# A change to a kernel

A Trainium2 kernel in Tile for eight cores. Each change is traced through the code before it is run; then its result is given, and at the end why.

## The reference

~~~python
import numpy as np
import jax
import jax.numpy as jnp
def _softmax(x, axis=-1):
    return jax.nn.softmax(x, axis=axis)
def _gelu(x):
    return jax.nn.gelu(x, approximate=True)
def _silu(x):
    return jax.nn.silu(x)
def _sigmoid(x):
    return jax.nn.sigmoid(x)
def _layernorm(x, axis=-1, eps=1e-05):
    m = jnp.mean(x, axis=axis, keepdims=True)
    v = jnp.var(x, axis=axis, keepdims=True)
    return (x - m) / jnp.sqrt(v + eps)
def _scatter_add(tgt, idx, src, axis=0):
    return tgt.at[idx].add(src)
def _segment_sum(src, seg, n):
    return jax.ops.segment_sum(src, seg, n)
kernel_name = 'mk_flamingo_gated_d1_seqx_r4_c4e83a'
def setup_float32(seed: int=0):
    np.random.seed(seed)
    _w = jnp.asarray
    def _rec_inputs():
        import jax
        import jax.numpy as jnp
        _rk = jax.random.key(0)
        x = 7.22e-05 + 1 * jax.random.normal(jax.random.fold_in(_rk, 1), (8, 512, 256), jnp.float32)
        _lenS = 512 - jax.random.randint(jax.random.fold_in(_rk, 7), (8,), 0, max(1, 512 // 4) + 1, jnp.int32)
        _lenS2 = 512 - jax.random.randint(jax.random.fold_in(_rk, 8), (8,), 0, max(1, 512 // 4) + 1, jnp.int32)
        _ctx_1024P = jax.random.normal(jax.random.fold_in(_rk, 11), (8, 16, 256), jnp.float32)
        _ctx_1024c = jax.random.dirichlet(jax.random.fold_in(_rk, 511), 0.3 * jnp.ones((16,), jnp.float32), (8, 512))
        _ctx_1024t = jnp.einsum('bsk,bkd->bsd', _ctx_1024c, _ctx_1024P)
        _ctx_1024t = _ctx_1024t * jax.lax.rsqrt(jnp.mean(jnp.square(_ctx_1024t)) + 1e-12) * 0.953939
        ctx_1024 = 4.13588e-05 + 0.999923 * (_ctx_1024t + 0.3 * jax.random.normal(jax.random.fold_in(_rk, 611), (8, 512, 256), jnp.float32))
        _g = jax.random.normal(jax.random.fold_in(_rk, 9001), (2, 1), jnp.float32)
        _g = jnp.sign(_g) * jnp.maximum(jnp.abs(_g), 1.0) + (_g == 0) * 1.0
        g_xattn = _g[0]
        g_ffn = _g[1]
        return (x, ctx_1024, g_xattn, g_ffn)
    x, ctx_1024, g_xattn, g_ffn = _rec_inputs()
    def _L0_xattn_setup():
        import jax, jax.numpy as jnp
        import numpy as np
        D_EMB = 256
        N_HEADS = 16
        D_K = D_EMB // N_HEADS
        B, L = (4, 512)
        key = jax.random.key(0)
        kx, kc, kq, kk, kv, ko = jax.random.split(key, 6)
        bound = float(np.sqrt(3.0 / D_EMB))
        uni = lambda k: jax.random.uniform(k, (D_EMB, D_EMB), jnp.float32, -bound, bound)
        return {'x': jax.random.normal(kx, (B, L, D_EMB), jnp.float32), 'context': jax.random.normal(kc, (B, L, D_EMB), jnp.float32), 'Wq': uni(kq), 'Wk': uni(kk), 'Wv': uni(kv), 'Wo': uni(ko)}
    _L0_xattn_all = _L0_xattn_setup()
    _L0_xattn_in = {k: v for k, v in _L0_xattn_all.items() if k in ('Wq', 'Wk', 'Wv', 'Wo')}
    del _L0_xattn_all
    def _L0_ffn_setup():
        import jax, jax.numpy as jnp
        import numpy as np
        H = 256
        I = 256
        E = 8
        key = jax.random.key(0)
        ks = jax.random.split(key, 8)
        s = 0.02
        x = jax.random.normal(ks[0], (4, 512, H), dtype=jnp.float32)
        Wg = jax.random.normal(ks[1], (H, E), dtype=jnp.float32) * s
        bg = jnp.zeros((E,), dtype=jnp.float32)
        W1 = jax.random.normal(ks[2], (E, H, I), dtype=jnp.float32) * s
        b1 = jnp.zeros((E, I), dtype=jnp.float32)
        W2 = jax.random.normal(ks[3], (E, I, H), dtype=jnp.float32) * s
        b2 = jnp.zeros((E, H), dtype=jnp.float32)
        return {'x': x, 'Wg': Wg, 'bg': bg, 'W1': W1, 'b1': b1, 'W2': W2, 'b2': b2}
    _L0_ffn_all = _L0_ffn_setup()
    _L0_ffn_in = {k: v for k, v in _L0_ffn_all.items() if k in ('Wg', 'bg', 'W1', 'b1', 'W2', 'b2')}
    del _L0_ffn_all
    return {'x': x, 'ctx_1024': ctx_1024, 'g_xattn': g_xattn, 'g_ffn': g_ffn, 'L0_xattn_Wq': _L0_xattn_in['Wq'], 'L0_xattn_Wk': _L0_xattn_in['Wk'], 'L0_xattn_Wv': _L0_xattn_in['Wv'], 'L0_xattn_Wo': _L0_xattn_in['Wo'], 'L0_ffn_Wg': _L0_ffn_in['Wg'], 'L0_ffn_bg': _L0_ffn_in['bg'], 'L0_ffn_W1': _L0_ffn_in['W1'], 'L0_ffn_b1': _L0_ffn_in['b1'], 'L0_ffn_W2': _L0_ffn_in['W2'], 'L0_ffn_b2': _L0_ffn_in['b2']}
def reference_float32(x, ctx_1024, g_xattn, g_ffn, L0_xattn_Wq, L0_xattn_Wk, L0_xattn_Wv, L0_xattn_Wo, L0_ffn_Wg, L0_ffn_bg, L0_ffn_W1, L0_ffn_b1, L0_ffn_W2, L0_ffn_b2):
    import jax
    import jax.numpy as jnp
    def _L0_xattn_ref(x, context, Wq, Wk, Wv, Wo):
        import jax, jax.numpy as jnp
        import numpy as np
        D_EMB = 256
        N_HEADS = 16
        D_K = D_EMB // N_HEADS
        B, L = (4, 512)
        b, length, d = x.shape
        Q = (x @ Wq.T).reshape(b, length, N_HEADS, D_K).swapaxes(-2, -1)
        K = (context @ Wk.T).reshape(b, length, N_HEADS, D_K).swapaxes(-2, -1)
        V = (context @ Wv.T).reshape(b, length, N_HEADS, D_K).swapaxes(-2, -1)
        qk = jnp.einsum('blih,bljh->blij', Q, K) / jnp.sqrt(jnp.asarray(D_K, x.dtype))
        attn = jax.nn.softmax(qk, axis=-1)
        valued = jnp.einsum('blij,bljh->blih', attn, V)
        concat = valued.swapaxes(-2, -1).reshape(b, length, d)
        return concat @ Wo.T
    def _L0_ffn_ref(x, Wg, bg, W1, b1, W2, b2):
        import jax, jax.numpy as jnp
        import numpy as np
        H = 256
        I = 256
        E = 8
        B, S, Hd = x.shape
        xf = x.reshape(-1, Hd)
        logits = xf @ Wg + bg
        gates = jax.nn.softmax(logits, axis=-1)
        idx = jnp.argmax(gates, axis=-1)
        h = jax.nn.gelu(jnp.einsum('th,ehi->tei', xf, W1) + b1, approximate=False)
        y = jnp.einsum('tei,eih->teh', h, W2) + b2
        out = jnp.take_along_axis(y, idx[:, None, None], axis=1)[:, 0, :]
        return out.reshape(B, S, Hd)
    x = x + jnp.tanh(g_xattn[0]) * _L0_xattn_ref(_layernorm(x, axis=-1), ctx_1024, L0_xattn_Wq, L0_xattn_Wk, L0_xattn_Wv, L0_xattn_Wo)
    x = x + jnp.tanh(g_ffn[0]) * _L0_ffn_ref(_layernorm(x, axis=-1), L0_ffn_Wg, L0_ffn_bg, L0_ffn_W1, L0_ffn_b1, L0_ffn_W2, L0_ffn_b2)
    return x
_drawn_inputs = setup_float32
def setup_float32(seed=0):
    import zlib
    import numpy as np
    out = dict(_drawn_inputs(seed))
    spreads = {'L0_ffn_bg': (0.0, 0.1), 'L0_ffn_b1': (0.0, 0.493), 'L0_ffn_b2': (0.0, 0.1)}
    factors = {}
    for name, (base, spread) in spreads.items():
        noise = np.random.default_rng([zlib.crc32(name.encode()), seed]).standard_normal(out[name].shape)
        drawn = base * np.exp(spread * noise) if base else spread * noise
        out[name] = jnp.asarray(drawn.astype(out[name].dtype))
    for name, factor in factors.items():
        out[name] = (out[name] * factor).astype(out[name].dtype)
    return out
def setup_inputs():
    return {k: jnp.asarray(v).astype(jnp.bfloat16) for k, v in setup_float32(0).items()}
def reference(**inputs):
    out = reference_float32(**{k: v.astype(jnp.float32) for k, v in inputs.items()})
    return jax.tree.map(lambda v: v.astype(jnp.bfloat16), out)
~~~

## The kernel

This version passes the check below. Lines that stand in the diff are not repeated here, as marked.

~~~python
from concourse import bass, mybir
from concourse.masks import make_identity
BF = mybir.dt.bfloat16
F32 = mybir.dt.float32
U32 = mybir.dt.uint32
# ... lines 6 to 226 stand in the diff
~~~

## The check

Each version is built for the chip and then run in the instruction-level simulator with its race detector on. The run must end, and the outputs must be finite and agree with the reference within bounds. A version can fail by a data race, a semaphore race, a deadlock, NaN or inf, wrong values, a read of memory that it has not written, or a refusal by the build. The simulator fills memory that was never written with NaN and refuses most reads of bytes that still belong to an earlier tile. Tile gives a tile its slot at its first write; tiles of one tag take their slots in the order in which the code first writes them, while other ready work may be reordered; a deadlock over slots is found when the kernel is built.

## Change 1, to the kernel above

~~~diff
--- before.py
+++ after.py
@@ -6,221 +6,409 @@
 ACT = mybir.ActivationFunctionType
 ALU = mybir.AluOpType
 AX = mybir.AxisListType
+ET = mybir.EngineType
 NT = 4
 G8 = [list(range(8))]
+PSUM_BUFS = {"tr": 1, "mm": 3, "z": 2, "x1": 2}
+LAG = 200
+TILE_PRIO = 4000
 def input_shard_spec():
     b = ("core_a", "core_b", "hbm")
     return {"x": (b, None, None), "ctx_1024": (b, None, None)}
+class Plan:
+    def __init__(self):
+        self.ops = {}
+    def add(self, name, eng, dur, deps, emit, alloc=None, free=(), tile=0, tab=None, after=0.0, bonus=0):
+        self.ops[name] = dict(
+            name=name, eng=eng, dur=dur, deps=list(deps), emit=emit, alloc=alloc, free=list(free),
+            tile=tile, tab=tab, after=after, bonus=bonus)
+    def schedule(self):
+        ops = self.ops
+        users = {n: [] for n in ops}
+        for o in ops.values():
+            for d in o["deps"]:
+                users[d].append(o["name"])
+        cp = {}
+        def path(n):
+            if n not in cp:
+                cp[n] = ops[n]["dur"] + max((path(u) + LAG for u in users[n]), default=0)
+            return cp[n]
+        for n in ops:
+            path(n)
+        prio = {n: cp[n] + (NT - o["tile"]) * TILE_PRIO + o["bonus"] for n, o in ops.items()}
+        end, start = {}, {}
+        free_at = {}
+        slots = {t: [0.0] * b for t, b in PSUM_BUFS.items()}
+        held = {}
+        table = None
+        todo = set(ops)
+        while todo:
+            best = None
+            for n in todo:
+                o = ops[n]
+                if any(d not in end for d in o["deps"]):
+                    continue
+                if o["alloc"] and not slots[o["alloc"][0]]:
+                    continue
+                t = max(free_at.get(o["eng"], 0.0), o["after"])
+                for d in o["deps"]:
+                    t = max(t, end[d] + (60 if ops[d]["eng"] == o["eng"] else LAG))
+                if o["alloc"]:
+                    t = max(t, min(slots[o["alloc"][0]]) + LAG)
+                key = (t - min(prio[n], 1e9) * 0.0, -prio[n])
+                if best is None or (t < best[0] - 1e-9) or (abs(t - best[0]) < 1e-9 and prio[n] > best[2]):
+                    best = (t, n, prio[n])
+            assert best, sorted(todo)
+            t, n, _ = best
+            o = ops[n]
+            for m in todo:
+                q = ops[m]
+                if q["eng"] != o["eng"] or prio[m] <= prio[n] or any(d not in end for d in q["deps"]):
+                    continue
+                if q["alloc"] and not slots[q["alloc"][0]]:
+                    continue
+                tm = max(free_at.get(q["eng"], 0.0), q["after"])
+                for d in q["deps"]:
+                    tm = max(tm, end[d] + (60 if ops[d]["eng"] == q["eng"] else LAG))
+                if q["alloc"]:
+                    tm = max(tm, min(slots[q["alloc"][0]]) + LAG)
+                if tm < t + min(o["dur"], 300) and prio[m] > prio[n]:
+                    if tm <= t + 150:
+                        n, t = m, tm
+                        o = ops[n]
+            dur = o["dur"]
+            if o["tab"] and o["tab"] != table:
+                dur += 1283
+                table = o["tab"]
+            if o["alloc"]:
+                tag, key = o["alloc"]
+                s = slots[tag]
+                s.remove(min(s))
+                held[key] = tag
+            start[n], end[n] = t, t + dur
+            free_at[o["eng"]] = t + dur
+            for key in o["free"]:
+                slots[held.pop(key)].append(end[n])
+            todo.remove(n)
+        self.start, self.end = start, end
+        return sorted(ops, key=lambda n: (start[n], end[n]))
+    def emit(self):
+        for n in self.schedule():
+            self.ops[n]["emit"]()
 def kernel(tc, ins, outs):
     nc = tc.nc
-    out = outs[0]
     with (
         tc.tile_pool(name="const", bufs=1) as cp,
-        tc.tile_pool(name="work", bufs=2) as wp,
-        tc.tile_pool(name="big", bufs=2) as bp,
-        tc.tile_pool(name="tr", bufs=2, space=bass.MemoryType.PSUM) as ptr,
-        tc.tile_pool(name="mm", bufs=4, space=bass.MemoryType.PSUM) as pmm,
-        tc.tile_pool(name="acc", bufs=2, space=bass.MemoryType.PSUM) as pacc,
+        tc.tile_pool(name="tr", bufs=PSUM_BUFS["tr"], space=bass.MemoryType.PSUM) as ptr,
+        tc.tile_pool(name="mm", bufs=PSUM_BUFS["mm"], space=bass.MemoryType.PSUM) as pmm,
+        tc.tile_pool(name="z", bufs=PSUM_BUFS["z"], space=bass.MemoryType.PSUM) as pz,
+        tc.tile_pool(name="x1", bufs=PSUM_BUFS["x1"], space=bass.MemoryType.PSUM) as px,
     ):
         every = [cp.tile([128, 8, 256], BF, name=f"every{t}") for t in range(NT)]
         with tc.collective(replica_groups=G8, shared_outs=[e[:] for e in every], sems=NT) as cc:
-            body(tc, nc, ins, out, cp, wp, bp, ptr, pmm, pacc, every, cc)
-def body(tc, nc, ins, out, cp, wp, bp, ptr, pmm, pacc, every, cc):
-    x_sb = cp.tile([128, NT, 256], BF, name="x_sb")
-    c_sb = cp.tile([128, NT, 256], BF, name="c_sb")
-    wn = {}
-    nc.sync.dma_start(out=x_sb[:], in_=ins["x"][0].rearrange("(p t) d -> p t d", t=NT))
-    nc.scalar.dma_start(out=c_sb[:], in_=ins["ctx_1024"][0].rearrange("(p t) d -> p t d", t=NT))
-    for i, w in enumerate(("Wq", "Wk", "Wv", "Wo")):
-        wn[w] = cp.tile([128, 2, 256], BF, name=f"n{w}")
-        eng = nc.sync if i % 2 == 0 else nc.scalar
-        eng.dma_start(out=wn[w][:], in_=ins["L0_xattn_" + w].rearrange("(c p) d -> p c d", p=128))
-    gx = cp.tile([128, 1], BF, name="gx")
-    gf = cp.tile([128, 1], BF, name="gf")
-    nc.gpsimd.dma_start(out=gx[:], in_=ins["g_xattn"][:].partition_broadcast(128))
-    nc.gpsimd.dma_start(out=gf[:], in_=ins["g_ffn"][:].partition_broadcast(128))
-    wg = cp.tile([128, 2, 8], BF, name="wg")
-    nc.sync.dma_start(out=wg[:], in_=ins["L0_ffn_Wg"].rearrange("(k p) e -> p k e", p=128))
-    bg = cp.tile([1, 8], BF, name="bg")
-    nc.scalar.dma_start(out=bg[:], in_=ins["L0_ffn_bg"][:].unsqueeze(0))
-    b1 = cp.tile([8, 256], BF, name="b1")
-    nc.sync.dma_start(out=b1[:], in_=ins["L0_ffn_b1"][:, :])
-    b2 = cp.tile([8, 256], BF, name="b2")
-    nc.scalar.dma_start(out=b2[:], in_=ins["L0_ffn_b2"][:, :])
-    w1 = cp.tile([128, 16, 256], BF, name="w1")
-    w2 = cp.tile([128, 16, 256], BF, name="w2")
-    nc.sync.dma_start(out=w1[:], in_=ins["L0_ffn_W1"].rearrange("e (k p) i -> p (e k) i", p=128))
-    nc.scalar.dma_start(out=w2[:], in_=ins["L0_ffn_W2"].rearrange("e (k p) i -> p (e k) i", p=128))
-    ident = cp.tile([128, 128], BF, name="ident")
-    make_identity(nc, ident[:])
-    ones = cp.tile([1, 128], BF, name="ones")
-    nc.gpsimd.memset(ones[:], 1.0)
-    iota8 = cp.tile([128, 8], F32, name="iota8")
-    nc.gpsimd.iota(iota8[:], [[1, 8]], base=0, channel_multiplier=0, allow_small_or_imprecise_dtypes=True)
-    tgx = cp.tile([128, 1], F32, name="tgx")
-    tgf = cp.tile([128, 1], F32, name="tgf")
-    nc.scalar.activation(tgx[:], gx[:], ACT.Tanh)
-    nc.scalar.activation(tgf[:], gf[:], ACT.Tanh)
-    mhalf = cp.tile([128, 1], F32, name="mhalf")
-    nc.gpsimd.memset(mhalf[:], -0.5)
-    wqkT = cp.tile([128, 2, 512], BF, name="wqkT")
-    wvT = cp.tile([128, 2, 256], BF, name="wvT")
-    woT = cp.tile([128, 2, 256], BF, name="woT")
+            with tc.manual_schedule(engines={ET.PE, ET.Activation, ET.DVE, ET.Pool, ET.SP}):
+                body(tc, nc, ins, outs[0], cp, dict(tr=ptr, mm=pmm, z=pz, x1=px), every, cc)
+def body(tc, nc, ins, out, cp, psum, every, cc):
+    P = Plan()
+    S = {}
+    def sb(name, shape, dt=BF):
+        S[name] = cp.tile(shape, dt, name=name)
+        return S[name]
+    def ps(tag, key, shape, dt=F32):
+        S[key] = psum[tag].tile(shape, dt, tag=tag, name=key)
+        return S[key]
+    V, A, PE, G = nc.vector, nc.scalar, nc.tensor, nc.gpsimd
+    x_sb = sb("x_sb", [128, NT, 256])
+    c_sb = sb("c_sb", [128, NT, 256])
+    xs = ins["x"][0].rearrange("(p t) d -> p t d", t=NT)
+    cs = ins["ctx_1024"][0].rearrange("(p t) d -> p t d", t=NT)
+    wn = {w: sb("n" + w, [128, 2, 256]) for w in ("Wq", "Wk", "Wv", "Wo")}
+    gx, gf = sb("gx", [128, 1]), sb("gf", [128, 1])
+    wg = sb("wg", [128, 2, 8])
+    bg = sb("bg", [1, 8])
+    b1 = sb("b1", [4, 4, 128])
+    b2 = sb("b2", [8, 256])
+    w1 = sb("w1", [128, 16, 256])
+    w2 = sb("w2", [128, 16, 256])
+    ident = sb("ident", [128, 128])
+    ones = sb("ones", [1, 128])
+    delta = sb("delta", [4, 4, 128])
+    iota8 = sb("iota8", [128, 8], F32)
+    mhalf = sb("mhalf", [128, 1], F32)
+    warm = sb("warm", [128, 512])
+    wqkT = sb("wqkT", [128, 2, 512])
+    wvT = sb("wvT", [128, 2, 256])
+    woT = sb("woT", [128, 2, 256])
+    tgx, tgf = sb("tgx", [128, 1], F32), sb("tgf", [128, 1], F32)
+    b2s = sb("b2s", [8, 256])
+    def wnat(w):
+        return ins["L0_xattn_" + w].rearrange("(c p) d -> p c d", p=128)
+    def dma(name, eng, dst, src, at):
+        e = {"sp": nc.sync, "act": nc.scalar, "pool": nc.gpsimd}[eng]
+        P.add(name, "dma_" + eng, 50, [], lambda: e.dma_start(out=dst, in_=src), bonus=1e6 - at)
+        P.add(name + ".in", "virt_" + name, 0, [name], lambda: None, after=at)
+    dma("d.x0", "sp", x_sb[:, 0, :], xs[:, 0, :], 2600)
+    dma("d.wq", "act", wn["Wq"][:], wnat("Wq"), 3000)
+    dma("d.c0", "sp", c_sb[:, 0, :], cs[:, 0, :], 3200)
+    dma("d.wk", "act", wn["Wk"][:], wnat("Wk"), 3600)
+    dma("d.wv", "sp", wn["Wv"][:], wnat("Wv"), 4000)
+    dma("d.x", "act", x_sb[:, 1:NT, :], xs[:, 1:NT, :], 4600)
+    dma("d.c", "sp", c_sb[:, 1:NT, :], cs[:, 1:NT, :], 5200)
+    dma("d.gx", "act", gx[:], ins["g_xattn"][:].partition_broadcast(128), 5250)
+    dma("d.wo", "sp", wn["Wo"][:], wnat("Wo"), 5600)
+    dma("d.gf", "act", gf[:], ins["g_ffn"][:].partition_broadcast(128), 5700)
+    dma("d.wg", "sp", wg[:], ins["L0_ffn_Wg"].rearrange("(k p) e -> p k e", p=128), 5900)
+    dma("d.bg", "act", bg[:], ins["L0_ffn_bg"][:].unsqueeze(0), 6000)
+    dma("d.b1", "sp", b1[:], ins["L0_ffn_b1"].rearrange("(b e) (c i) -> (e c) b i", b=4, c=2), 6100)
+    dma("d.b2", "sp", b2[:], ins["L0_ffn_b2"][:, :], 6200)
+    dma("d.w1", "sp", w1[:], ins["L0_ffn_W1"].rearrange("e (k p) i -> p (e k) i", p=128), 9500)
+    dma("d.w2", "sp", w2[:], ins["L0_ffn_W2"].rearrange("e (k p) i -> p (e k) i", p=128), 12700)
+    P.add("c.warm", "dve", 150, [], lambda: V.memset(warm[:], 0.0), bonus=1e6)
+    P.add("c.ident", "pool", 600, [], lambda: make_identity(nc, ident[:]), bonus=1e6)
+    def c_delta():
+        G.memset(delta[:], 1.0)
+        G.affine_select(out=delta[:], in_=delta[:], pattern=[[-1, 4], [0, 128]], compare_op=ALU.is_equal,
+                        fill=0.0, base=0, channel_multiplier=1)
+    P.add("c.delta", "pool", 700, ["c.ident"], c_delta)
+    P.add("c.misc", "pool", 200, ["c.ident"], lambda: (
+        G.memset(mhalf[:], -0.5), G.memset(ones[:], 1.0),
+        G.iota(iota8[:], [[1, 8]], base=0, channel_multiplier=0, allow_small_or_imprecise_dtypes=True)), bonus=1e5)
+    def warmup():
+        wps = ps("z", "warm_ps", [128, 512])
+        for _ in range(6):
+            PE.matmul(wps[:], lhsT=warm[:, 0:128], rhs=warm[:], start=True, stop=True)
+    P.add("c.warmup", "pe", 2400, ["c.warm"], warmup, alloc=("z", "warm_ps"), free=["warm_ps"], bonus=1e6)
+    P.add("c.tgx", "act", 100, ["d.gx.in"], lambda: A.activation(tgx[:], gx[:], ACT.Tanh), tab="exp")
+    P.add("c.tgf", "act", 100, ["d.gf.in"], lambda: A.activation(tgf[:], gf[:], ACT.Tanh), tab="exp")
+    P.add("c.b2s", "dve", 200, ["d.b2.in", "c.tgf"],
+          lambda: V.tensor_scalar(b2s[:], b2[:], tgf[0:8, :], None, op0=ALU.mult))
     for w in ("Wq", "Wk", "Wv", "Wo"):
-        for k in range(2):
-            pt = ptr.tile([128, 2, 128], BF, tag="tr")
-            for c in range(2):
-                nc.tensor.transpose(pt[:, c, :], wn[w][:, c, k * 128:(k + 1) * 128], ident[:])
+        key = "wt" + w
+        def tr(w=w, key=key):
+            pt = ps("tr", key, [128, 2, 256], BF)
+            for k in range(2):
+                for c in range(2):
+                    PE.transpose(pt[:, k, c * 128:(c + 1) * 128], wn[w][:, c, k * 128:(k + 1) * 128], ident[:])
+        P.add(key, "pe", 300, [f"d.{w.lower()}.in", "c.ident"], tr, alloc=("tr", key))
+        def ev(w=w, key=key):
+            pt = S[key]
             if w in ("Wq", "Wk"):
                 off = 0 if w == "Wq" else 256
-                dst = wqkT[:, k, off:off + 256].rearrange("p (i h) -> p h i", h=16)
-                src = pt[:].rearrange("p c (h i) -> p (c h) i", i=16)
+                dst = wqkT[:, :, off:off + 256].rearrange("p k (i h) -> p k h i", h=16)
+                src = pt[:].rearrange("p k (h i) -> p k h i", i=16)
                 if w == "Wq":
-                    nc.scalar.activation(dst, src, ACT.Copy, scale=0.25)
+                    A.activation(dst, src, ACT.Copy, scale=0.25)
                 else:
-                    nc.vector.tensor_copy(dst, src)
+                    V.tensor_copy(dst, src)
             elif w == "Wv":
-                nc.scalar.copy(wvT[:, k, :], pt[:].rearrange("p c o -> p (c o)"))
+                A.copy(wvT[:], pt[:])
             else:
-                nc.scalar.activation(woT[:, k, :], pt[:].rearrange("p c o -> p (c o)"), ACT.Copy, scale=tgx[:])
-    b2s = cp.tile([8, 256], BF, name="b2s")
-    nc.gpsimd.tensor_scalar(b2s[:], b2[:], tgf[0:8, :], None, op0=ALU.mult)
-    def rstd_of(mv):
-        r = wp.tile([128, 1], F32, tag="rstd", bufs=4)
-        ve = wp.tile([128, 1], F32, tag="ve", bufs=4)
-        nc.gpsimd.tensor_scalar(ve[:], mv[:, 1:2], 1e-5, None, op0=ALU.add)
-        nc.gpsimd.tensor_tensor(r[:], ve[:], mhalf[:], op=ALU.pow)
+                A.activation(woT[:], pt[:], ACT.Copy, scale=tgx[:])
+        P.add(key + ".e", "dve" if w == "Wk" else "act", 600 if w in ("Wk", "Wo") else 478,
+              [key] + (["c.tgx"] if w == "Wo" else []), ev, free=[key])
+    def rstd(t, tag, deps, bonus=0):
+        ve, r, mv = sb(f"ve{tag}{t}", [128, 1], F32), sb(f"r{tag}{t}", [128, 1], F32), S[f"mv{tag}{t}"]
+        P.add(f"{tag}ve{t}", "dve", 70, deps,
+              lambda: V.tensor_scalar(ve[:], mv[:, 1:2], 1e-5, None, op0=ALU.add), tile=t)
+        P.add(f"{tag}r{t}", "pool", 505, [f"{tag}ve{t}", "c.misc"],
+              lambda: G.tensor_tensor(r[:], ve[:], mhalf[:], op=ALU.pow), tile=t)
         return r
     for t in range(NT):
+        add = lambda name, eng, dur, deps, emit, t=t, **kw: P.add(f"{name}{t}", eng, dur, deps, emit, tile=t, **kw)
+        n = lambda *names, t=t: [f"{m}{t}" for m in names]
+        xd = ["d.x0.in"] if t == 0 else ["d.x.in"]
+        cd = ["d.c0.in"] if t == 0 else ["d.c.in"]
         xt = x_sb[:, t, :]
-        st = wp.tile([128, 6], F32, tag="st")
-        mv = wp.tile([128, 2], F32, tag="mv")
-        nc.vector.bn_stats(st[:], xt)
-        nc.vector.bn_aggr(mv[:], st[:])
-        r = rstd_of(mv)
-        xn = wp.tile([128, 256], BF, tag="xn")
-        nc.vector.tensor_scalar(xn[:], xt, mv[:, 0:1], r[:], op0=ALU.subtract, op1=ALU.mult)
-        pt = ptr.tile([128, 4, 128], BF, tag="tr")
-        for k in range(2):
-            nc.tensor.transpose(pt[:, k, :], xn[:, k * 128:(k + 1) * 128], ident[:])
-            nc.tensor.transpose(pt[:, 2 + k, :], c_sb[:, t, k * 128:(k + 1) * 128], ident[:])
-        xcT = wp.tile([128, 4, 128], BF, tag="xcT")
-        nc.scalar.copy(xcT[:], pt[:])
-        qk_ps = pmm.tile([128, 512], F32, tag="mm")
-        for k in range(2):
-            nc.tensor.matmul(qk_ps[:, 0:256], lhsT=xcT[:, k, :], rhs=wqkT[:, k, 0:256], start=k == 0, stop=k == 1)
-        for k in range(2):
-            nc.tensor.matmul(qk_ps[:, 256:512], lhsT=xcT[:, 2 + k, :], rhs=wqkT[:, k, 256:512], start=k == 0, stop=k == 1)
-        v_ps = pmm.tile([128, 256], F32, tag="mm")
-        for k in range(2):
-            nc.tensor.matmul(v_ps[:], lhsT=xcT[:, 2 + k, :], rhs=wvT[:, k, :], start=k == 0, stop=k == 1)
-        qk = wp.tile([128, 512], BF, tag="qk")
-        nc.scalar.copy(qk[:], qk_ps[:])
-        v = wp.tile([128, 256], BF, tag="v")
-        nc.scalar.copy(v[:], v_ps[:])
-        p1 = bp.tile([128, 16, 16, 16], BF, tag="prod")
-        q3 = qk[:, 0:256].rearrange("p (i h) -> p i h", h=16)
-        k3 = qk[:, 256:512].rearrange("p (j h) -> p j h", h=16)
-        sh = [128, 16, 16, 16]
-        nc.vector.tensor_tensor(
-            p1[:], q3.unsqueeze(2).to_broadcast(sh), k3.unsqueeze(1).to_broadcast(sh), op=ALU.mult)
-        s_ps = pmm.tile([128, 16, 16], F32, tag="mm")
-        for h in range(16):
-            nc.tensor.matmul(s_ps[:], lhsT=ident[:], rhs=p1[:, :, :, h], start=h == 0, stop=h == 15)
-        nmx = wp.tile([128, 16], BF, tag="nmx")
-        nc.vector.tensor_reduce(nmx[:], s_ps[:], axis=AX.X, op=ALU.max, negate=True)
-        nc.tensor.matmul(s_ps[:], lhsT=ident[:], rhs=nmx[:].unsqueeze(2).to_broadcast([128, 16, 16]),
-                         start=False, stop=True, skip_group_check=True)
-        e = wp.tile([128, 16, 16], BF, tag="e")
-        nc.scalar.activation(e[:], s_ps[:], ACT.Exp)
-        p2 = bp.tile([128, 16, 16, 16], BF, tag="prod")
+        st, mv = sb(f"sta{t}", [128, 6], F32), sb(f"mva{t}", [128, 2], F32)
+        xn, xT, cT = sb(f"xn{t}", [128, 256]), sb(f"xT{t}", [128, 2, 128]), sb(f"cT{t}", [128, 2, 128])
+        q, k_, v = sb(f"q{t}", [128, 256]), sb(f"k{t}", [128, 256]), sb(f"v{t}", [128, 256])
+        add("ast", "dve", 335, xd, lambda st=st, xt=xt: V.bn_stats(st[:], xt))
+        add("amv", "dve", 75, n("ast"), lambda st=st, mv=mv: V.bn_aggr(mv[:], st[:]))
+        r = rstd(t, "a", n("amv"))
+        if t == 0:
+            add("axn", "dve", 200, n("amv"), lambda xn=xn, xt=xt, mv=mv: V.tensor_scalar(
+                xn[:], xt, mv[:, 0:1], None, op0=ALU.subtract))
+        else:
+            add("axn", "dve", 256, n("amv", "ar"), lambda xn=xn, xt=xt, mv=mv, r=r: V.tensor_scalar(
+                xn[:], xt, mv[:, 0:1], r[:], op0=ALU.subtract, op1=ALU.mult))
+        def ctr(t=t):
+            pt = ps("tr", f"ctp{t}", [128, 2, 128], BF)
+            for k in range(2):
+                PE.transpose(pt[:, k, :], c_sb[:, t, k * 128:(k + 1) * 128], ident[:])
+        add("ctr", "pe", 160, cd + ["c.ident"], ctr, alloc=("tr", f"ctp{t}"))
+        add("cte", "act", 264, n("ctr"), lambda t=t, cT=cT: A.copy(cT[:], S[f"ctp{t}"][:]), free=[f"ctp{t}"])
+        def xtr(t=t, xn=xn):
+            pt = ps("tr", f"xtp{t}", [128, 2, 128], BF)
+            for k in range(2):
+                PE.transpose(pt[:, k, :], xn[:, k * 128:(k + 1) * 128], ident[:])
+        add("xtr", "pe", 160, n("axn"), xtr, alloc=("tr", f"xtp{t}"))
+        add("xte", "act", 264, n("xtr"), lambda t=t, xT=xT: A.copy(xT[:], S[f"xtp{t}"][:]), free=[f"xtp{t}"])
+        def qkmm(t=t, xT=xT, cT=cT):
+            p = ps("mm", f"qkp{t}", [128, 512])
+            for k in range(2):
+                PE.matmul(p[:, 0:256], lhsT=xT[:, k, :], rhs=wqkT[:, k, 0:256], start=k == 0, stop=k == 1)
+            for k in range(2):
+                PE.matmul(p[:, 256:512], lhsT=cT[:, k, :], rhs=wqkT[:, k, 256:512], start=False, stop=k == 1,
+                          skip_group_check=True)
+        add("qk", "pe", 440, n("xte", "cte") + ["wtWq.e", "wtWk.e"], qkmm, alloc=("mm", f"qkp{t}"))
+        if t == 0:
+            add("qe", "act", 358, n("qk", "ar"), lambda t=t, q=q, r=r: A.activation(
+                q[:], S[f"qkp{t}"][:, 0:256], ACT.Copy, scale=r[:]))
+        else:
+            add("qe", "act", 264, n("qk"), lambda t=t, q=q: A.copy(q[:], S[f"qkp{t}"][:, 0:256]))
+        add("ke", "act", 264, n("qk", "qe"), lambda t=t, k_=k_: A.copy(k_[:], S[f"qkp{t}"][:, 256:512]),
+            free=[f"qkp{t}"])
+        def vmm(t=t, cT=cT):
+            p = ps("mm", f"vp{t}", [128, 256])
+            for k in range(2):
+                PE.matmul(p[:], lhsT=cT[:, k, :], rhs=wvT[:, k, :], start=k == 0, stop=k == 1)
+        add("vm", "pe", 220, n("cte") + ["wtWv.e"], vmm, alloc=("mm", f"vp{t}"))
+        add("vev", "act", 264, n("vm"), lambda t=t, v=v: A.copy(v[:], S[f"vp{t}"][:]), free=[f"vp{t}"])
+        p1 = sb(f"p1_{t}", [128, 16, 16, 16])
+        sh = [128, 8, 16, 16]
+        q3 = q[:].rearrange("p (i h) -> p i h", h=16)
+        k3 = k_[:].rearrange("p (j h) -> p j h", h=16)
         v3 = v[:].rearrange("p (h j) -> p h j", j=16)
-        nc.vector.tensor_tensor(
-            p2[:], e[:].unsqueeze(2).to_broadcast(sh), v3.unsqueeze(1).to_broadcast(sh), op=ALU.mult)
-        val_ps = pmm.tile([128, 512], F32, tag="mm")
-        for j in range(16):
-            nc.tensor.matmul(val_ps[:, 256:272], lhsT=ident[:], rhs=e[:, :, j], start=j == 0, stop=j == 15)
-        for j in range(16):
-            nc.tensor.matmul(val_ps[:, 0:256], lhsT=ident[:], rhs=p2[:, :, :, j], start=j == 0, stop=j == 15)
-        rs = wp.tile([128, 16], F32, tag="rs")
-        nc.vector.reciprocal(rs[:], val_ps[:, 256:272])
-        vn = wp.tile([128, 256], BF, tag="vn")
-        nc.vector.tensor_tensor(
+        e = sb(f"e{t}", [128, 16, 16])
+        nmx = sb(f"nmx{t}", [128, 16])
+        p2 = sb(f"p2_{t}", [128, 16, 16, 16])
+        rs = sb(f"rs{t}", [128, 16], F32)
+        vn = sb(f"vn{t}", [128, 256])
+        for f in range(2):
+            sl = slice(f * 8, f * 8 + 8)
+            add(f"P1{f}_", "dve", 1130, n("qe", "ke"), lambda p1=p1, q3=q3, k3=k3, sl=sl: V.tensor_tensor(
+                p1[:, sl], q3[:, sl].unsqueeze(2).to_broadcast(sh), k3.unsqueeze(1).to_broadcast(sh), op=ALU.mult))
+            def smm(t=t, f=f, sl=sl, p1=p1):
+                if f == 0:
+                    ps("mm", f"sp{t}", [128, 16, 16])
+                for h in range(16):
+                    PE.matmul(S[f"sp{t}"][:, sl, :], lhsT=ident[:], rhs=p1[:, sl, :, h], start=f == 0 and h == 0,
+                              stop=h == 15, skip_group_check=True)
+            add(f"S{f}_", "pe", 900, n(f"P1{f}_") + (n("S0_") if f else []), smm,
+                alloc=("mm", f"sp{t}") if f == 0 else None)
+        add("mx", "dve", 331, n("S0_", "S1_"), lambda t=t, nmx=nmx: V.tensor_reduce(
+            nmx[:], S[f"sp{t}"][:], axis=AX.X, op=ALU.max, negate=True))
+        add("sub", "pe", 110, n("mx"), lambda t=t, nmx=nmx: PE.matmul(
+            S[f"sp{t}"][:], lhsT=ident[:], rhs=nmx[:].unsqueeze(2).to_broadcast([128, 16, 16]),
+            start=False, stop=True, skip_group_check=True))
+        add("exp", "act", 264, n("sub"), lambda t=t, e=e: A.activation(e[:], S[f"sp{t}"][:], ACT.Exp),
+            free=[f"sp{t}"], tab="exp")
+        for f in range(2):
+            sl = slice(f * 8, f * 8 + 8)
+            add(f"P2{f}_", "dve", 1130, n("exp", "vev"), lambda p2=p2, e=e, v3=v3, sl=sl: V.tensor_tensor(
+                p2[:, sl], e[:, sl].unsqueeze(2).to_broadcast(sh), v3.unsqueeze(1).to_broadcast(sh), op=ALU.mult))
+            def vlm(t=t, f=f, sl=sl, p2=p2):
+                o = S[f"vlp{t}"][:, 0:256].rearrange("p (i h) -> p i h", h=16)
+                for j in range(16):
+                    PE.matmul(o[:, sl, :], lhsT=ident[:], rhs=p2[:, sl, :, j], start=False, stop=j == 15,
+                              skip_group_check=True)
+            add(f"VL{f}_", "pe", 900, n(f"P2{f}_", "sum"), vlm)
+        def summ(t=t, e=e):
+            p = ps("mm", f"vlp{t}", [128, 512])
+            for j in range(16):
+                PE.matmul(p[:, 256:272], lhsT=ident[:], rhs=e[:, :, j], start=j == 0, stop=j == 15)
+        add("sum", "pe", 420, n("exp"), summ, alloc=("mm", f"vlp{t}"))
+        add("rs", "dve", 165, n("VL0_", "VL1_"), lambda t=t, rs=rs: V.reciprocal(rs[:], S[f"vlp{t}"][:, 256:272]))
+        add("vn", "dve", 335, n("rs"), lambda t=t, vn=vn, rs=rs: V.tensor_tensor(
             vn[:].rearrange("p (h i) -> p i h", i=16),
-            val_ps[:, 0:256].rearrange("p (i h) -> p i h", h=16),
-            rs[:].unsqueeze(2).to_broadcast([128, 16, 16]), op=ALU.mult)
-        pt = ptr.tile([128, 2, 128], BF, tag="tr")
-        for k in range(2):
-            nc.tensor.transpose(pt[:, k, :], vn[:, k * 128:(k + 1) * 128], ident[:])
-        vT = wp.tile([128, 2, 128], BF, tag="vT")
-        nc.scalar.copy(vT[:], pt[:])
-        x1 = pacc.tile([128, 256], F32, tag="x1")
-        nc.tensor.matmul(x1[:], lhsT=ident[:], rhs=xt, start=True, stop=False)
-        for k in range(2):
-            nc.tensor.matmul(x1[:], lhsT=vT[:, k, :], rhs=woT[:, k, :], start=False, stop=k == 1)
-        st = wp.tile([128, 6], F32, tag="st")
-        mv = wp.tile([128, 2], F32, tag="mv")
-        nc.vector.bn_stats(st[:], x1[:])
-        nc.vector.bn_aggr(mv[:], st[:])
-        r = rstd_of(mv)
-        xn = wp.tile([128, 256], BF, tag="xn")
-        nc.vector.tensor_scalar(xn[:], x1[:], mv[:, 0:1], r[:], op0=ALU.subtract, op1=ALU.mult)
-        pt = ptr.tile([128, 2, 128], BF, tag="tr")
-        for k in range(2):
-            nc.tensor.transpose(pt[:, k, :], xn[:, k * 128:(k + 1) * 128], ident[:])
-        xT = wp.tile([128, 2, 128], BF, tag="xT")
-        nc.scalar.copy(xT[:], pt[:])
-        lg = pmm.tile([128, 8], F32, tag="mm")
-        for k in range(2):
-            nc.tensor.matmul(lg[:], lhsT=xT[:, k, :], rhs=wg[:, k, :], start=k == 0, stop=False)
-        nc.tensor.matmul(lg[:], lhsT=ones[:], rhs=bg[:], start=False, stop=True)
-        m8 = wp.tile([128, 8], F32, tag="m8")
-        nc.vector.max(m8[:], lg[:])
-        i8 = wp.tile([128, 8], U32, tag="i8")
-        nc.vector.max_index(i8[:], m8[:], lg[:])
-        i8f = wp.tile([128, 1], F32, tag="i8f")
-        nc.vector.tensor_copy(i8f[:], i8[:, 0:1])
-        oh = wp.tile([128, 8], BF, tag="oh")
-        nc.vector.tensor_scalar(oh[:], iota8[:], i8f[:], None, op0=ALU.is_equal)
-        pt = ptr.tile([8, 128], BF, tag="tr")
-        nc.tensor.transpose(pt[:], oh[:], ident[:])
-        ohT = wp.tile([8, 128], BF, tag="ohT")
-        nc.scalar.copy(ohT[:], pt[:])
-        msk = wp.tile([128, 8, 128], BF, tag="msk")
-        for half in range(2):
-            mp = pmm.tile([128, 4, 128], F32, tag="mm")
-            for q in range(4):
-                ex = half * 4 + q
-                nc.tensor.matmul(mp[:, q, :], lhsT=oh[:, ex:ex + 1].to_broadcast([128, 128]), rhs=ident[:],
-                                 start=True, stop=True)
-            nc.scalar.copy(msk[:, half * 4:half * 4 + 4, :], mp[:])
-        sh4 = [128, 8, 2, 128]
-        xm = wp.tile(sh4, BF, tag="xm")
-        nc.vector.tensor_tensor(xm[:], xT[:].unsqueeze(1).to_broadcast(sh4),
-                                msk[:].unsqueeze(2).to_broadcast(sh4), op=ALU.mult)
-        z = pmm.tile([128, 256], F32, tag="mm")
-        nc.tensor.matmul(z[:], lhsT=ohT[:], rhs=b1[:], start=True, stop=False)
-        for ex in range(8):
-            for k in range(2):
-                nc.tensor.matmul(z[:], lhsT=xm[:, ex, k, :], rhs=w1[:, ex * 2 + k, :], start=False,
-                                 stop=ex == 7 and k == 1)
-        hg = wp.tile([128, 256], BF, tag="hg")
-        nc.scalar.activation(hg[:], z[:], ACT.Gelu)
-        pt = ptr.tile([128, 2, 128], BF, tag="tr")
-        for k in range(2):
-            nc.tensor.transpose(pt[:, k, :], hg[:, k * 128:(k + 1) * 128], ident[:])
-        hT = wp.tile([128, 2, 128], BF, tag="hT")
-        nc.scalar.activation(hT[:], pt[:], ACT.Copy, scale=tgf[:])
-        hm = wp.tile(sh4, BF, tag="hm")
-        nc.vector.tensor_tensor(hm[:], hT[:].unsqueeze(1).to_broadcast(sh4),
-                                msk[:].unsqueeze(2).to_broadcast(sh4), op=ALU.mult)
-        nc.tensor.matmul(x1[:], lhsT=ohT[:], rhs=b2s[:], start=False, stop=False, skip_group_check=True)
-        for ex in range(8):
-            for k in range(2):
-                nc.tensor.matmul(x1[:], lhsT=hm[:, ex, k, :], rhs=w2[:, ex * 2 + k, :], start=False,
-                                 stop=ex == 7 and k == 1, skip_group_check=True)
-        y = wp.tile([128, 256], BF, tag="y", bufs=4)
-        nc.scalar.copy(y[:], x1[:])
-        inc = cc.remote_dma_broadcast_einops(every[t][:], y[:], remote_sem=cc.sems[t], repeat="R p f -> S p R f")
-        cc.wait_inc(cc.sems[t], inc, acquire=[every[t][:]])
-        nc.sync.dma_start(out=out.rearrange("r (p t) d -> t p r d", t=NT)[t], in_=every[t][:])
+            S[f"vlp{t}"][:, 0:256].rearrange("p (i h) -> p i h", h=16),
+            rs[:].unsqueeze(2).to_broadcast([128, 16, 16]), op=ALU.mult), free=[f"vlp{t}"])
+        vT = sb(f"vT{t}", [128, 2, 128])
+        def vtr(t=t, vn=vn):
+            pt = ps("tr", f"vtp{t}", [128, 2, 128], BF)
+            for k in range(2):
+                PE.transpose(pt[:, k, :], vn[:, k * 128:(k + 1) * 128], ident[:])
+        add("vtr", "pe", 160, n("vn"), vtr, alloc=("tr", f"vtp{t}"))
+        add("vte", "act", 264, n("vtr"), lambda t=t, vT=vT: A.copy(vT[:], S[f"vtp{t}"][:]), free=[f"vtp{t}"])
+        def x1mm(t=t, xt=xt, vT=vT):
+            p = ps("x1", f"x1p{t}", [128, 512])
+            PE.matmul(p[:, 0:256], lhsT=ident[:], rhs=xt, start=True, stop=False)
+            for k in range(2):
+                PE.matmul(p[:, 0:256], lhsT=vT[:, k, :], rhs=woT[:, k, :], start=False, stop=k == 1)
+        add("x1m", "pe", 330, n("vte") + ["wtWo.e"], x1mm, alloc=("x1", f"x1p{t}"))
+        st2, mv2 = sb(f"stb{t}", [128, 6], F32), sb(f"mvb{t}", [128, 2], F32)
+        xn2, x2T = sb(f"xn2_{t}", [128, 256]), sb(f"x2T{t}", [128, 2, 128])
+        add("bst", "dve", 331, n("x1m"), lambda t=t, st2=st2: V.bn_stats(st2[:], S[f"x1p{t}"][:, 0:256]))
+        add("bmv", "dve", 75, n("bst"), lambda st2=st2, mv2=mv2: V.bn_aggr(mv2[:], st2[:]))
+        r2 = rstd(t, "b", n("bmv"))
+        add("bxn", "dve", 452, n("br"), lambda t=t, xn2=xn2, mv2=mv2, r2=r2: V.tensor_scalar(
+            xn2[:], S[f"x1p{t}"][:, 0:256], mv2[:, 0:1], r2[:], op0=ALU.subtract, op1=ALU.mult))
+        def btr(t=t, xn2=xn2):
+            pt = ps("tr", f"btp{t}", [128, 2, 128], BF)
+            for k in range(2):
+                PE.transpose(pt[:, k, :], xn2[:, k * 128:(k + 1) * 128], ident[:])
+        add("btr", "pe", 160, n("bxn"), btr, alloc=("tr", f"btp{t}"))
+        add("bte", "act", 264, n("btr"), lambda t=t, x2T=x2T: A.copy(x2T[:], S[f"btp{t}"][:]), free=[f"btp{t}"])
+        def lgm(t=t, x2T=x2T):
+            lg = S[f"x1p{t}"][:, 256:264]
+            for k in range(2):
+                PE.matmul(lg, lhsT=x2T[:, k, :], rhs=wg[:, k, :], start=False, stop=False, skip_group_check=True)
+            PE.matmul(lg, lhsT=ones[:], rhs=bg[:], start=False, stop=True, skip_group_check=True)
+        add("lg", "pe", 100, n("bte") + ["d.wg.in", "d.bg.in", "c.misc"], lgm)
+        m8, i8, oh = sb(f"m8{t}", [128, 8], F32), sb(f"i8{t}", [128, 8], U32), sb(f"oh{t}", [128, 8])
+        i8f = sb(f"i8f{t}", [128, 1], F32)
+        ohT = sb(f"ohT{t}", [8, 128])
+        add("m8", "dve", 130, n("lg"), lambda t=t, m8=m8: V.max(m8[:], S[f"x1p{t}"][:, 256:264]))
+        add("i8", "dve", 140, n("m8"), lambda t=t, m8=m8, i8=i8: V.max_index(i8[:], m8[:], S[f"x1p{t}"][:, 256:264]))
+        add("i8f", "dve", 130, n("i8"), lambda i8=i8, i8f=i8f: V.tensor_copy(i8f[:], i8[:, 0:1]))
+        add("oh", "dve", 133, n("i8f"), lambda i8f=i8f, oh=oh: V.tensor_scalar(
+            oh[:], iota8[:], i8f[:], None, op0=ALU.is_equal))
+        def otr(t=t, oh=oh):
+            pt = ps("tr", f"otp{t}", [8, 128], BF)
+            PE.transpose(pt[:], oh[:], ident[:])
+        add("otr", "pe", 60, n("oh"), otr, alloc=("tr", f"otp{t}"))
+        add("ote", "act", 158, n("otr"), lambda t=t, ohT=ohT: A.copy(ohT[:], S[f"otp{t}"][:]), free=[f"otp{t}"])
+        msk = sb(f"msk{t}", [128, 8, 128])
+        for hf in range(2):
+            def mm(t=t, hf=hf, oh=oh):
+                p = ps("z", f"mp{t}_{hf}", [128, 4, 128])
+                for qd in range(4):
+                    PE.matmul(p[:, qd, :], lhsT=oh[:, hf * 4 + qd:hf * 4 + qd + 1].to_broadcast([128, 128]),
+                              rhs=ident[:], start=True, stop=True)
+            add(f"M{hf}_", "pe", 220, n("oh"), mm, alloc=("z", f"mp{t}_{hf}"))
+            add(f"Me{hf}_", "act", 572, n(f"M{hf}_") + ["c.tgf"], lambda t=t, hf=hf, msk=msk: A.activation(
+                msk[:, hf * 4:hf * 4 + 4, :], S[f"mp{t}_{hf}"][:], ACT.Copy, scale=tgf[:]), free=[f"mp{t}_{hf}"])
+        g = sb(f"g{t}", [128, 8, 2, 128])
+        hm = sb(f"hm{t}", [128, 8, 2, 128])
+        for b in range(4):
+            def zm(t=t, b=b, x2T=x2T):
+                p = ps("z", f"zp{t}_{b}", [128, 4, 128])
+                PE.matmul(p[:], lhsT=b1[:, b, :], rhs=delta[:], start=True, stop=False)
+                for ec in range(4):
+                    ex, c = b * 2 + ec // 2, ec % 2
+                    for k in range(2):
+                        PE.matmul(p[:, ec, :], lhsT=w1[:, ex * 2 + k, c * 128:(c + 1) * 128], rhs=x2T[:, k, :],
+                                  start=False, stop=ec == 3 and k == 1)
+            add(f"z{b}_", "pe", 660, n("bte") + ["d.w1.in", "d.b1.in", "c.delta"], zm, alloc=("z", f"zp{t}_{b}"))
+            add(f"g{b}_", "act", 478, n(f"z{b}_"), lambda t=t, b=b, g=g: A.activation(
+                g[:, 2 * b:2 * b + 2], S[f"zp{t}_{b}"][:].rearrange("p (e c) n -> p e c n", c=2), ACT.Gelu),
+                free=[f"zp{t}_{b}"], tab="gelu")
+        add("yb", "pe", 110, n("ote") + ["c.b2s"] + n("bxn"), lambda t=t, ohT=ohT: PE.matmul(
+            S[f"x1p{t}"][:, 0:256], lhsT=ohT[:], rhs=b2s[:], start=False, stop=True, skip_group_check=True))
+        for hf in range(2):
+            sh4 = [128, 4, 2, 128]
+            es = slice(hf * 4, hf * 4 + 4)
+            add(f"hm{hf}_", "dve", 600, n(f"g{2 * hf}_", f"g{2 * hf + 1}_", f"Me{hf}_"),
+                lambda hm=hm, g=g, msk=msk, es=es: V.tensor_tensor(
+                    hm[:, es], g[:, es], msk[:, es].unsqueeze(2).to_broadcast(sh4), op=ALU.mult))
+            def ym(t=t, hf=hf, hm=hm):
+                for ex in range(hf * 4, hf * 4 + 4):
+                    for c in range(2):
+                        PE.matmul(S[f"x1p{t}"][:, 0:256], lhsT=hm[:, ex, c, :], rhs=w2[:, ex * 2 + c, :], start=False,
+                                  stop=True, skip_group_check=True)
+            add(f"y{hf}_", "pe", 880, n(f"hm{hf}_", "yb") + ["d.w2.in"], ym)
+        y = sb(f"y{t}", [128, 256])
+        add("ye", "act", 264, n("y0_", "y1_"), lambda t=t, y=y: A.copy(y[:], S[f"x1p{t}"][:, 0:256]), free=[f"x1p{t}"])
+        def send(t=t, y=y):
+            inc = cc.remote_dma_broadcast_einops(every[t][:], y[:], remote_sem=cc.sems[t], repeat="R p f -> S p R f")
+            cc.wait_inc(cc.sems[t], inc, acquire=[every[t][:]])
+        add("send", "pool", 100, n("ye"), send)
+        add("store", "dma_sp", 50, n("send"), lambda t=t: nc.sync.dma_start(
+            out=out.rearrange("r (p t) d -> t p r d", t=NT)[t], in_=every[t][:]), after=0)
+    order = ["exp0", "exp1", "exp2", "g3_0", "exp3", "g0_1"]
+    for a, b in zip(order, order[1:]):
+        if b.startswith("exp"):
+            P.ops[b]["deps"].append(a)
+    P.ops["g0_0"]["deps"].append("exp2")
+    P.ops["g0_1"]["deps"].append("exp3")
+    P.emit()
~~~

### Trace

1. Hunks in order.
- Constants: `PSUM_BUFS` (tr 1, mm 3, z 2, x1 2), `LAG`, `TILE_PRIO`, `ET`.
- Class `Plan`: a list scheduler in Python that orders closures and calls them.
- `kernel`: new PSUM pools, no rotating SBUF pools, `tc.manual_schedule` inside the collective.
- `body`: one const tile per name and per `t`; DMAs split for tile 0; `b1` as [4,4,128]; `delta`, `warm`.
- Attention: halves of P1/S and P2/VL, rstd of tile 0 moved to q.
- FFN: all experts computed transposed in `z`, masked after Gelu; logits in columns 256:264 of the x1 bank.
- End: `ye`, `send`, `store`; extra deps over `exp` and `g`.

2. Space. PSUM: 1+3+2+2 = 8 tiles. The largest are [128,512] F32 = 2048 B, one bank each, so 8 of 8 banks. SBUF: constants about 49 KiB (`every` 16 KiB, w1 and w2 16 KiB). Each `t` takes p1 and p2 16 KiB, g and hm 8 KiB, msk 2 KiB, twelve 512 B tiles 6 KiB, and small ones, near 33 KiB. Four make about 132 KiB. About 181 KiB in all, clear of the roughly 208 KiB that the Trainium skill's SBUF page gives as usable.

3. Can an op be emitted before its producer? `t = max(t, end[d] + (60 ... else LAG))` makes each start later than its deps' ends, and the list is sorted by start. So writer precedes reader wherever a dep path exists. Paths: `qk` has `wtWq.e`, `wtWk.e`; `vm` has `wtWv.e`; `x1m` has `wtWo.e`; `lg` has wg, bg and `c.misc` (ones, and iota8 for `oh` behind it); `z` has w1, b1, `c.delta`; `yb` has `c.b2s`; `y` has w2; `Me` and `c.b2s` have `c.tgf`; `qe` of tile 0 has `ar`. `bxn` reads mv2 through `br`, `bve`, `bmv`. `ident` lies behind every transpose. No reader lacks its writer.

4. Slots. Is the `free=` op the last user of its tile? qkp: `ke`, which depends on `qe`. sp: `exp`, after `sub`, after `mx`. vlp: `vn`, after `rs`, after VL0 and VL1. x1p: `ye`, after y0 and y1, each after `yb`, which is after `ote` (hence `oh`, `i8`, `m8`, `lg`) and `bxn`. mp and zp: their single ACT reader. All are last.
An alloc starts at `min(slots[...]) + LAG`, after the end of the freeing op, and every alloc is on PE with rising `free_at`. So in emitted order a slot has always been released before reuse.

5. Can the planner stick at `assert best`? tr is held only until its own evacuation. mm: sp needs q and k only; vlp needs `vev`, and `vm` is ready from `cte`, well before any `exp`. Added edges: exp1 after exp0, exp2 after exp1, exp3 after `g3_0`, `g0_0` after exp2, `g0_1` after exp3. If `zp1_0` sits in one z slot waiting for exp3, the other slot still serves `z3_0`; g1_1 to g3_1 carry no such edge. exp2 needs no z. sp3 holds one mm slot while tile 0 goes through the other two. x1: x1p2 waits for `ye0`, which needs z, tr and, through `g0_0` after exp2, mm, but no further x1 slot. No cycle. The emitted order is one topological list, so each in-order queue is consistent with it.

6. PSUM bits. `qkmm`: the first matmul with start=True clears the bank's bits; columns 256:512 use start=False, find clear bits, overwrite, then k=1 adds. `smm`: start only at f=0, h=0; S1 depends on S0, and columns 128:255 are clear at its h=0, so overwrite, then add up to h=15. `sub` adds on set bits. `summ` starts the vlp bank at 256:272; VL depends on `sum`, so columns 0:127 and 128:255 are clear and j=0 overwrites. `x1mm` starts on 0:256; `lg` at 256:264 finds clear bits. `yb` and y add onto set bits in 0:256. No later start falls in these banks while they live. The Trainium skill's PSUM page states exactly this overwrite-where-clear rule.

7. `zm`: start=True over all 512 columns with `b1[:, b, :]` (K=4) and `delta`. Then ec=0..3, k=0,1 add into `p[:, ec, :]` with start=False, last with stop. The group is opened over the full region and every slice lies inside it, closed by the final stop. No `skip_group_check` is given; whether slices of an open group are accepted is not printed. The bits themselves are right.

8. `delta` values: affine value is p − q; kept 1.0 where equal, else 0. Memset precedes the select on all four partitions. b1 partition is e*2+c, block b: source steps 256 and 128 merge into one partition step of 128. So z[i, ec, n] starts from b1[2b+ec//2, (ec%2)*128+i]. For b=3, ec=3: expert 7, c=1, matching `ex, c = b*2 + ec//2, ec % 2`. w1's slice has K = input rows of chunk k and M = hidden chunk c; the moving x2T[:, k] has tokens. Correct.

9. Mask: lhsT `oh[:, ex]` broadcast, rhs ident gives oh[n, ex] on every row; scaled by tgf. hm[:, ex, c, n] as lhsT against w2[:, ex*2+c] gives token rows. b2s already carries tgf. Scaling is applied once on each branch.

10. Attention algebra. Tile 0: q = rstd·((x−m)·Wq/4), rows are tokens, so r per partition is right. Weight eviction: column o = h*16+i goes to i*16+h; the one-shot 4-D form does the same for both k. p1 slices i in 0:8 and 8:16 against all j. `vn` reads (i h) and writes (h i). Tanh factor: woT carries tgx.

11. Operand rules. `vn` has one PSUM tensor; max, max_index and reciprocal take one. GpSimd touches only SBUF (pow, affine_select, iota). Matmul outputs stay inside one bank. ACT writes bf16 to SBUF. hm's inputs both start at partition 0.

12. PSUM collisions: x1p is written by PE in `lg` while DVE reads? `lg` follows `bte`, hence `bxn`; `yb` follows `oh`. ACT's `ye` follows all. In sp, `sub` follows `mx`. The declared deps alone order each pair across engines.

13. Collective: each t has its own `cc.sems[t]`; send precedes its wait in Pool's order, and all cores run one program, so wait t needs only the peers' send t. Pool work behind it (rstd of later tiles) cannot precede any peer's send t. How `manual_schedule` treats the collective's own signals is not printed.

14. Weighing. No fault was found. The riskiest new access is `lg` writing 256:264 of the live x1 bank without start; the `start=True` in `x1mm` closes it, since it cleared those bits. Remaining doubt lies in the group check of `zm` and in manual scheduling around the collective. The forecast is a pass.

Verdict before the run: it passes the check (chance of passing: 79 in 100).

### Result

The version passed the check.

## Why change 1 passed

A near version gave wrong values:

~~~text
AssertionError: relative error 9.917161e-01 > 2e-2
assert 0.9917160543088347 < 0.02
~~~

From that version to this one:

~~~diff
--- before.py
+++ after.py
@@ -249,5 +249,6 @@
                 PE.matmul(p[:, 0:256], lhsT=xT[:, k, :], rhs=wqkT[:, k, 0:256], start=k == 0, stop=k == 1)
             for k in range(2):
-                PE.matmul(p[:, 256:512], lhsT=cT[:, k, :], rhs=wqkT[:, k, 256:512], start=k == 0, stop=k == 1)
+                PE.matmul(p[:, 256:512], lhsT=cT[:, k, :], rhs=wqkT[:, k, 256:512], start=False, stop=k == 1,
+                          skip_group_check=True)
         add("qk", "pe", 440, n("xte", "cte") + ["wtWq.e", "wtWk.e"], qkmm, alloc=("mm", f"qkp{t}"))
         if t == 0:
@@ -282,5 +283,6 @@
                     ps("mm", f"sp{t}", [128, 16, 16])
                 for h in range(16):
-                    PE.matmul(S[f"sp{t}"][:, sl, :], lhsT=ident[:], rhs=p1[:, sl, :, h], start=h == 0, stop=h == 15)
+                    PE.matmul(S[f"sp{t}"][:, sl, :], lhsT=ident[:], rhs=p1[:, sl, :, h], start=f == 0 and h == 0,
+                              stop=h == 15, skip_group_check=True)
             add(f"S{f}_", "pe", 900, n(f"P1{f}_") + (n("S0_") if f else []), smm,
                 alloc=("mm", f"sp{t}") if f == 0 else None)
@@ -299,5 +301,6 @@
                 o = S[f"vlp{t}"][:, 0:256].rearrange("p (i h) -> p i h", h=16)
                 for j in range(16):
-                    PE.matmul(o[:, sl, :], lhsT=ident[:], rhs=p2[:, sl, :, j], start=j == 0, stop=j == 15)
+                    PE.matmul(o[:, sl, :], lhsT=ident[:], rhs=p2[:, sl, :, j], start=False, stop=j == 15,
+                              skip_group_check=True)
             add(f"VL{f}_", "pe", 900, n(f"P2{f}_", "sum"), vlm)
         def summ(t=t, e=e):
@@ -340,6 +343,6 @@
             lg = S[f"x1p{t}"][:, 256:264]
             for k in range(2):
-                PE.matmul(lg, lhsT=x2T[:, k, :], rhs=wg[:, k, :], start=k == 0, stop=False)
-            PE.matmul(lg, lhsT=ones[:], rhs=bg[:], start=False, stop=True)
+                PE.matmul(lg, lhsT=x2T[:, k, :], rhs=wg[:, k, :], start=False, stop=False, skip_group_check=True)
+            PE.matmul(lg, lhsT=ones[:], rhs=bg[:], start=False, stop=True, skip_group_check=True)
         add("lg", "pe", 100, n("bte") + ["d.wg.in", "d.bg.in", "c.misc"], lgm)
         m8, i8, oh = sb(f"m8{t}", [128, 8], F32), sb(f"i8{t}", [128, 8], U32), sb(f"oh{t}", [128, 8])
@@ -410,4 +413,2 @@
     P.ops["g0_1"]["deps"].append("exp3")
     P.emit()
-    import builtins
-    builtins._plan = P
~~~

It could most easily have broken in the x1 bank. `x1mm` puts residual plus attention in columns 0:256, `lg` writes 256:264 of the same bank, and `yb` and `ym` then add onto 0:256 with start=False. `lg` runs with `start=False, stop=False, skip_group_check=True`: the bits of its columns were cleared by the start in `x1mm`, so it overwrites there and leaves the bits of 0:256 set.

In the near version `lg` had `start=k == 0`. By the Trainium skill's PSUM page, a start clears the bits of the whole 2 KiB bank on the quadrants written, not the data. `yb` then overwrote x1 with the selected b2s row, and y added the expert output onto that, so the residual was lost.

The score bank had the same fault. `start=h == 0` at f=1 cleared the bits of S0's columns 0:127, so `sub` replaced those scores with the negated maximum. `start=f == 0 and h == 0` keeps them.

Both give finite wrong values, as in `relative error 9.917161e-01`. The message names no bank; the lost residual is likely the larger part. Each edit alone: not run.

On a chip. No chip run of this version is shown, and a pass in the simulator leaves that open.

The trace in hindsight. The forecast was right. Step 6 decided it, and step 14 named the access that the near version breaks. Step 3 is false in "`ident` lies behind every transpose": `xtr0` depends only on `axn0`, whose chain ends at `d.x0.in`. Planned times protect it: `c.ident` lasts 600, while `d.x0.in` has after=2600. Step 12 is false in "The declared deps alone order each pair across engines": in `Plan` the deps fix only the order in which the closures are called, and the waits between engines are those that Tile generates. Step 13 is false in "send precedes its wait in Pool's order" and "cannot precede any peer's send t": `cc.wait_inc` has no block_collective, so it executes nothing on Pool, and the store's read of `every[t]` waits instead. Step 5's "well before any `exp`" was a guess at planned times. The pass shows that the planner did not stick, and it settles the group check in step 7 and the manual scheduling in step 13.

To carry over. When several matmul groups share one PSUM bank, check for each start whether a later start=False matmul still has to add onto other columns of that bank. Where such a start comes after it in that bank and on the same quadrants, a finished group that is only read is safe; one that is added to later is not.
